# A change to a kernel

A Trainium2 kernel in raw Bass. Each change is traced through the code before it is run; then its result is given, and at the end why.

## The inputs

The reference program's inputs, by name, type and shape:

~~~text
x: float32 [128, 32, 256]
ctx_1024: float32 [128, 257, 256]
mask_1x1xSxS2_bk0: bool [1, 1, 32, 257]
L0_xattn_Wq: float32 [256, 256]
L0_xattn_bq: float32 [256]
L0_xattn_Wk: float32 [256, 256]
L0_xattn_bk: float32 [256]
L0_xattn_Wv: float32 [256, 256]
L0_xattn_bv: float32 [256]
L0_xattn_Wo: float32 [256, 256]
L0_xattn_bo: float32 [256]
L0_attn_W_in: float32 [256, 1024]
L0_attn_b_in: float32 [1024]
L0_attn_conv_w: float32 [512, 1, 4]
L0_attn_conv_b: float32 [512]
L0_attn_A: float32 [512, 16]
L0_attn_C: float32 [512, 16]
L0_attn_Dp: float32 [512]
L0_attn_W_out: float32 [512, 256]
L0_attn_b_out: float32 [256]
L0_ffn_gate_w: float32 [16, 256]
L0_ffn_e_bias: float32 [16]
L0_ffn_gate_proj: float32 [16, 128, 256]
L0_ffn_up_proj: float32 [16, 128, 256]
L0_ffn_down_proj: float32 [16, 256, 128]
L0_ffn_shared_gate_w: float32 [128, 256]
L0_ffn_shared_up_w: float32 [128, 256]
L0_ffn_shared_down_w: float32 [256, 128]
~~~

## The kernel

This version passes the check below. Parts that the changes do not touch are left out, as marked.

~~~python
import concourse.bass as bass
from concourse import mybir
from concourse.alu_op_type import AluOpType as ALU
from contextlib import ExitStack
F32 = mybir.dt.float32
F32R = mybir.dt.float32r
ACT = mybir.ActivationFunctionType
AX = mybir.AxisListType.X
P = 128
BATCH, SEQ, DM = 128, 32, 256
KEYS = 257
HEADS, DK = 16, 16
TOK = BATCH * SEQ
NT = TOK // P
CH = DM // P
BLK = 512
NB = TOK // BLK
TPB = BLK // P
BPB = BLK // SEQ
EI = 512
ECH = EI // P
# ... lines 22 to 26 left out
EPS = 1e-5
NEG = -3.0e38
SCALE = 0.25
PAIRS = BATCH // 2
PK = 2 * KEYS
WIN = 258
K_UNITS = tuple((lo, cols, o) for lo, cols in ((0, WIN), (WIN, PK - WIN)) for o in range(CH))
def wait(eng, sem, count):
    if isinstance(count, int) and count <= 0:
        return
    eng.wait_ge(sem, count)
class Chain:
    def __init__(self, eng, sem):
        self.eng, self.sem, self.base, self.n = eng, sem, 0, 0
    def at(self, base):
        self.base, self.n = base, 0
    def add(self, ins):
        self.n += 1
        ins.then_inc(self.sem, 1)
    def sync(self):
        wait(self.eng, self.sem, self.base + self.n)
    def link(self, ins):
        self.add(ins)
        self.sync()
def settle(nc, spot):
    nc.vector.memset(spot, 0.0)
def split_matmul(nc, out, lhs, rhs, start, stop, **kw):
    nc.tensor.matmul(out, lhs[0], rhs[0], start=start, stop=False, **kw)
    nc.tensor.matmul(out, lhs[1], rhs[0], start=False, stop=False, **kw)
    return nc.tensor.matmul(out, lhs[0], rhs[1], start=False, stop=stop, **kw)
class Mem:
    def __init__(self, nc, ctx, tag):
        self.nc, self.ctx, self.tag = nc, ctx, tag
    def sb(self, name, shape, dt=F32):
        return self.ctx.enter_context(self.nc.sbuf_tensor(f"{self.tag}_{name}", shape, dt))
    def ps(self, name, shape=(P, 512)):
        return self.ctx.enter_context(self.nc.psum_tensor(f"{self.tag}_{name}", list(shape), F32))
    def sem(self, name):
        return self.ctx.enter_context(self.nc.semaphore(f"{self.tag}_{name}"))
def inverse_deviation(nc, m, c):
    ve, sd = m.sb("ve", [P, NT]), m.sb("sd", [P, NT])
    var_ready, sqrt_ready, rstd_ready = m.sem("var_ready"), m.sem("sqrt_ready"), m.sem("rstd_ready")
    def on_dve(dve):
        nc.vector.tensor_scalar(ve[:, :], c["mv"][:, :, 1], EPS, None, ALU.add).then_inc(var_ready, 1)
        dve.wait_ge(sqrt_ready, 1)
        nc.vector.reciprocal(c["rstd"][:, :], sd[:, :]).then_inc(rstd_ready, 1)
        dve.wait_ge(rstd_ready, 1)
    def on_act(act):
# ... lines 75 to 155 stand in the diff
            ch.link(pool.affine_select(out=c["ident"][:, :], in_=c["ident"][:, :], compare_op=ALU.not_equal,
                                       fill=1.0, base=0, pattern=[[-1, P]], channel_multiplier=1))
            ch.link(pool.affine_select(out=c["head_rows"][:, :], in_=c["head_rows"][:, :], compare_op=ALU.is_ge,
# ... lines 159 to 161 left out
            for k, (tile, rows, n) in enumerate(((c["quarter"], SEQ, 4), (fours, 4, 16))):
                ch.link(pool.memset(tile[:, :], 1.0))
                ch.link(pool.affine_select(out=tile[:, :], in_=tile[:, :], compare_op=ALU.is_ge,
# ... lines 165 to 345 stand in the diff
        p_blk = m.sb("p_blk", [P, P])
        prob = m.sb("prob", [P, 2, 4, KEYS])
        least = [m.sb(f"least{i}", [P, 4]) for i in range(2)]
# ... lines 349 to 356 left out
        stats, mv_tile = m.sb("stats", [P, 6]), m.sb("mv_tile", [P, 2])
        sc = [m.ps(f"sc{i}") for i in range(4)]
        pj = [m.ps(f"pj{i}") for i in range(3)]
        k_bank = (2, 0, 1, 2)
        ob = m.ps("ob")
# ... lines 362 to 375 stand in the diff
                         ).then_inc(S[f"ctx_in{par}"], 16)
        def load_vw(sp, t):
            wait(sp, S["y_ready"], t)
            for half in range(2):
                for o in range(CH):
                    sp.dma_start(vw[half * 32 + o * 16:half * 32 + o * 16 + 16, :],
                                 a["vw"][bass.ds(t, 1), o * 32 + half * 16:o * 32 + half * 16 + 16, :].rearrange(
                                     "a p n -> (a p) n")).then_inc(S["vw_in"], 16)
        @block.sync
        def _(sp):
            with sp.Fori(0, PAIRS // 2 - 1) as j:
                load(sp, sp.snap(j * 2 + 2), 0)
                load(sp, sp.snap(j * 2 + 3), 1)
                load_vw(sp, j)
            load_vw(sp, NT - 1)
# ... lines 391 to 451 left out
                             c["query_of"][:, :], start=True, stop=True, tile_position=(0, 32 * par)
# ... lines 453 to 471 left out
                nc.tensor.matmul(yb, oT[:, ci, :], c["w_o"][:, ci, :], start=ci == 0, stop=False)
# ... lines 473 to 494 left out
        def _(pe):
# ... lines 496 to 508 left out
        def act_k(act, n, us):
            for u in us:
                lo, cols, o = K_UNITS[u]
                act.wait_ge(S["kp_ready"], n * 4 + u + 1)
                wait(act, S["s_ready"], n * 8)
                nc.scalar.activation(k[:, o, lo:lo + cols], pj[k_bank[u]][:, 0:cols], ACT.Identity,
                                     bias=c["b_qk"][:, 1, o:o + 1]).then_inc(S["k123_ready"], 1)
        def act_ctx(act, n, par):
            arrived(act, n, par)
            wait(act, S["vp_ready"], n * 2 - 2)
            nc.scalar.activation(ctx_hi[par][:, :, :], ctx_raw[par][:, :, :], ACT.Copy
                                 ).then_inc(S["ctx_hi_ready"], 1)
# ... lines 521 to 527 left out
        def act_pT(act, n, b):
            act.wait_ge(S["t_ready"], n * 4 + b * 2 + 1)
            wait(act, S["av_ready"], n * 2 + b - 1)
            nc.scalar.activation(pT[b][:, 0, :], sc[2 * b][:, :], ACT.Copy).then_inc(S["pT0_ready"], 1)
        def act_step(act, n, par, k_next=True):
# ... lines 533 to 537 left out
                act_k(act, n + 1, (1, 2, 3))
            act_pT(act, n, 0)
# ... lines 540 to 546 stand in the diff
            with act.Fori(0, PAIRS // 2 - 2) as j:
                turn[0] = j
# ... lines 549 to 552 left out
        def pool_ctx(pool, n, par):
            pool.wait_ge(S["ctx_hi_ready"], n + 1)
            nc.gpsimd.tensor_tensor(ctx_lo[par][:, :, :], ctx_raw[par][:, :, :], ctx_hi[par][:, :, :].bitcast(F32),
                                    ALU.subtract).then_inc(S["ctx_lo_ready"], 1)
# ... lines 557 to 562 left out
        def pool_q(pool, n, b):
            wait(pool, S["s_ready"], n * 8 - 4 + b * 4)
            q = c["q"][:, :, bass.ds((n * 2 + b) * SEQ, SEQ)]
            nc.gpsimd.tensor_tensor(q_now[b][:, :, :, :], q.unsqueeze(2).to_broadcast([P, CH, 2, SEQ]),
                                    c["odd_even"][:, :].unsqueeze(1).unsqueeze(3).to_broadcast([P, CH, 2, SEQ]),
                                    ALU.mult).then_inc(S["q_ready"], 1)
        def pool_step(pool, n, par, more=True):
# ... lines 570 to 572 left out
            if more:
                for b in range(2):
                    pool_q(pool, n + 1, b)
# ... lines 576 to 588 stand in the diff
                pool_step(pool, j * 2 + 2, 0)
                pool_step(pool, j * 2 + 3, 1)
            pool_step(pool, PAIRS - 2, 0)
            pool_step(pool, PAIRS - 1, 1, False)
        def dve_k(dve, n):
            lo, cols, o = K_UNITS[0]
            dve.wait_ge(S["kp_ready"], n * 4 + 1)
            wait(dve, S["s_ready"], n * 8)
            nc.vector.tensor_scalar(k[:, o, lo:lo + cols], pj[k_bank[0]][:, 0:cols], c["b_qk"][:, 1, o:o + 1], None, ALU.add
                                    ).then_inc(S["k0_ready"], 1)
# ... lines 599 to 615 left out
        def dve_inv(dve, n, b, h):
            dve.wait_ge(S["exp_ready"], n * 8 + b * 4 + 2 * h + 2)
            wait(dve, S["norm_ready"], n * 4 + b * 2 + h - 3)
            nc.vector.reciprocal(inv[b][:, 2 * h:2 * h + 2], total[b][:, 2 * h:2 * h + 2]).then_inc(S["inv_ready"], 1)
# ... lines 620 to 623 left out
        def dve_p_last(dve, n):
            dve.wait_ge(S["norm_ready"], n * 4 + 4)
            wait(dve, S["t_last_ready"], n)
            nc.vector.tensor_tensor(p_last[:, :, :],
                                    prob[:, :, :, KEYS - 1].rearrange("p b g -> p (b g)").unsqueeze(1).to_broadcast([P, 4, 8]),
                                    c["quarter"][:, :].unsqueeze(2).to_broadcast([P, 4, 8]), ALU.mult
                                    ).then_inc(S["p_last_ready"], 1)
# ... lines 631 to 637 stand in the diff
                                    last_ps[rows, :].unsqueeze(1).to_broadcast([32, 2, SEQ]),
                                    c["batch_rows"][rows, :].unsqueeze(2).to_broadcast([32, 2, SEQ]), ALU.mult
                                    ).then_inc(S["p_blk_ready"], 1)
        def dve_o(dve, ch, n, par, b):
            dve.wait_ge(S["av_ready"], n * 2 + 2)
            o = ob[:, b * P:(b + 1) * P].rearrange("p (g e q) -> p g e q", g=CH, e=2)
            ch.link(nc.vector.tensor_scalar(o_even[b][:, :, :], o[:, :, 0, :], c["odd_even"][:, 0:1], None, ALU.mult))
            if b == 0 and par == 0:
                wait(dve, S["y_ready"], n // 2 if isinstance(n, int) else turn[0] + 1)
            q0 = (par * 2 + b) * SEQ
            nc.vector.scalar_tensor_tensor(out=oT[:, :, q0:q0 + SEQ], in0=o[:, :, 1, :], scalar=c["odd_even"][:, 1:2],
                                           in1=o_even[b][:, :, :], op0=ALU.mult, op1=ALU.add
                                           ).then_inc(S["oT_ready"], 1)
# ... lines 651 to 666 left out
                ch.add(nc.vector.tensor_reduce(c["mv"][:, bass.ds(t, 1), :].rearrange("p a d -> p (a d)"),
                                               mv_tile[:, :].unsqueeze(2), AX, ALU.add))
        def dve_step(dve, ch, n, par, k_next=True):
# ... lines 670 to 722 left out
HTOK = TOK // HALF
HBATCH = BATCH // HALF
WG, WD = 2 * CH * P, DM
def recurrent(nc, a, c):
    with ExitStack() as ctx:
        m = Mem(nc, ctx, "rec")
        xT = [[m.sb(f"xT{k}{i}", [P, CH, BLK], F32R) for k in ("h", "l")] for i in range(2)]
        xn = m.sb("xn", [P, TPB * DM])
# ... lines 731 to 738 left out
        stats = [m.sb(f"stats{i}", [P, 6]) for i in range(2)]
# ... lines 740 to 742 left out
        tp, up = [yp[:, i, :] for i in range(CH)], yp[:, 2, 0:P]
        op = px + pz
        S = {k: m.sem(k) for k in ("xn_ready", "tp_ready", "hi_ready", "lo_ready", "proj_ready", "x_part", "conv_start",
                                   "padded", "conv_step", "conv_ready", "up_ready", "u_ready", "sum_ready", "h_ready",
                                   "A_zero", "z_ready", "sig_ready", "yp_ready", "dir_ready", "gated", "op_ready",
                                   "x_ready", "biased", "stat_step", "tap_bias_ready")}
        block = ctx.enter_context(nc.Block())
        rstd_dve, rstd_act = inverse_deviation(nc, m, c)
        w_in = [m.sem(f"w_in{i}") for i in range(CH)]
        w_raw = conv[:, ECH - 1, HTOK:].rearrange("p (c n) -> p c n", c=CH)
        rest_in, w_high, w_low = m.sem("rest_in"), m.sem("w_high"), m.sem("w_low")
# ... lines 754 to 775 left out
            def transposes(n):
                pe.wait_ge(S["xn_ready"], n + 1)
                wait(pe, S["hi_ready"], n * CH)
                wait(pe, S["lo_ready"], n * CH)
                for ci in range(CH):
                    for t in range(TPB):
                        last = nc.tensor.transpose(tp[ci][:, t * P:(t + 1) * P],
                                                   xn[:, t * DM + ci * P:t * DM + (ci + 1) * P], c["ident"][:, :])
                last.then_inc(S["tp_ready"], 1)
# ... lines 785 to 847 left out
            def high(n):
                for ci in range(CH):
                    act.wait_ge(S["tp_ready"], n + 1)
                    wait(act, S["z_ready"], (n - 1) * ECH)
                    nc.scalar.activation(xT[n % 2][0][:, ci, :], tp[ci], ACT.Copy).then_inc(S["hi_ready"], 1)
# ... lines 853 to 935 left out
        def _(dve):
            cv = c["cols"]
            def normalise(n):
                wait(dve, S["tp_ready"], n)
                for t in range(TPB):
                    ti = n * TPB + t
                    last = nc.vector.tensor_scalar(xn[:, t * DM:(t + 1) * DM], c["x_tok"][:, ti, :],
                                                   c["mv"][:, ti, 0:1], c["rstd"][:, ti:ti + 1], ALU.subtract, ALU.mult)
                last.then_inc(S["xn_ready"], 1)
            def low(n):
                for ci in range(CH):
                    dve.wait_ge(S["hi_ready"], n * CH + ci + 1)
                    hi, lo = xT[n % 2]
                    nc.vector.tensor_tensor(lo[:, ci, :], tp[ci], hi[:, ci, :].bitcast(F32), ALU.subtract
                                            ).then_inc(S["lo_ready"], 1)
            def convolution(g):
                for j in range(ECH):
# ... lines 953 to 960 left out
                    for i in range(TAPS - 1):
                        if i > 0:
                            dve.wait_ge(S["conv_step"], (g * ECH + j) * (TAPS - 2) + i)
                        ins = nc.vector.scalar_tensor_tensor(
# ... lines 965 to 1027 left out
        xn = [m.sb(f"xn{i}", [P, TPB * DM]) for i in range(2)]
# ... lines 1029 to 1033 left out
        norm = [m.sb(f"norm{i}", [P, NT]) for i in range(2)]
        weight = c["weight"][:, :, :]
        w_raw = c["w_raw"]
# ... lines 1037 to 1041 left out
        tp = [m.ps(f"tp{i}") for i in range(CH)]
# ... lines 1043 to 1046 left out
        S = {k: m.sem(k) for k in (
            "gw_in", "bias_in", "zeroed", "gw_ready", "xn_ready", "tp_ready", "hi_ready", "lo_ready", "lg_ready",
            "logT_ready", "tok_ready", "score_ready", "chain",
            "sg_ready", "su_ready", "s_act", "s_h", "s_hi", "s_lo", "s_y", "s_x",
            "w_in0", "w_in1", "w_hi_ready", "w_lo_first", "w_lo_ready", "g_ready", "u_ready", "act_ready", "h_ready",
            "h_hi_ready", "h_lo_ready", "y_ready", "x_ready", "stored", "shift_ready")}
        rstd_dve, rstd_act = inverse_deviation(nc, m, c)
        block = ctx.enter_context(nc.Block())
# ... lines 1055 to 1094 left out
            def transposes(b):
                pe.wait_ge(S["xn_ready"], b + 1)
                wait(pe, S["hi_ready"], b * CH)
                wait(pe, S["lo_ready"], b * CH)
                for ci in range(CH):
                    for t in range(TPB):
                        last = nc.tensor.transpose(tp[ci][:, t * P:(t + 1) * P],
                                                   xn[b % 2][:, t * DM + ci * P:t * DM + (ci + 1) * P], c["ident"][:, :])
                last.then_inc(S["tp_ready"], 1)
# ... lines 1104 to 1196 left out
            def normalise(b):
                wait(act, S["tp_ready"], b - 1)
                for t in range(TPB):
                    ti = b * TPB + t
                    last = nc.scalar.activation(xn[b % 2][:, t * DM:(t + 1) * DM], c["x_tok"][:, ti, :], ACT.Identity,
                                                bias=shift[:, ti:ti + 1], scale=c["rstd"][:, ti:ti + 1])
                last.then_inc(S["xn_ready"], 1)
            def high(b):
                act.wait_ge(S["tp_ready"], b + 1)
                for ci in range(CH):
                    nc.scalar.activation(xTh[:, ci, b * BLK:(b + 1) * BLK], tp[ci][:, :], ACT.Copy
                                         ).then_inc(S["hi_ready"], 1)
# ... lines 1209 to 1292 left out
            def low(i, ipar, slot):
                pool.wait_ge(S["h_hi_ready"], i + 1)
                nc.gpsimd.tensor_tensor(h_lo[slot][:, :], h[ipar][:, :], h_hi[slot][:, :].bitcast(F32), ALU.subtract
                                        ).then_inc(S["h_lo_ready"], 1)
            pool.memset(gw_raw[:, :, :], 0.0).then_inc(S["zeroed"], 1)
            nc.gpsimd.tensor_tensor(pick[:, :], c["ident"][:, 0:NE], c["ident"][:, 32:32 + NE], ALU.add
                                    ).then_inc(S["gw_ready"], 1)
# ... lines 1300 to 1324 left out
            def low(b):
                cols = slice(b * BLK, (b + 1) * BLK)
                for ci in range(CH):
                    dve.wait_ge(S["hi_ready"], b * CH + ci + 1)
                    tt(xTl[:, ci, cols], tp[ci][:, :], xTh[:, ci, cols].bitcast(F32), ALU.subtract
                       ).then_inc(S["lo_ready"], 1)
# ... lines 1331 to 1364 left out
            nc.vector.scalar_tensor_tensor(out=shift[:, :], in0=c["mv"][:, :, 0], scalar=-1.0, in1=c["rstd"][:, :],
                                           op0=ALU.mult, op1=ALU.mult).then_inc(S["shift_ready"], 1)
# ... lines 1367 to 1461 left out
def build(nc, a, out):
    with ExitStack() as ctx:
        m = Mem(nc, ctx, "g")
        c = {"x_tok": m.sb("x_tok", [P, NT, DM]), "mv": m.sb("mv", [P, NT, 2]), "rstd": m.sb("rstd", [P, NT]),
             "ident": m.sb("ident", [P, P])}
        with ExitStack() as actx:
            ma = Mem(nc, actx, "c")
            for name, shape, dt in (
                    ("head_rows", [P, 8], F32), ("odd_even", [P, 2], F32),
                    ("quarter", [P, 4], F32), ("query_of", [P, SEQ], F32), ("batch_rows", [64, 2], F32),
                    ("mask_add", [P, KEYS], F32), ("b_qk", [P, 2, CH], F32),
                    ("b_v", [P, CH], F32), ("b_o", [P, DM], F32), ("w_o", [P, CH, DM], F32),
# ... lines 1474 to 1485 stand in the diff
            for name, shape, dt in (
                    ("A", [P, ECH, 32], F32), ("C_T", [P, EI], F32), ("w_out", [P, ECH, DM], F32),
# ... lines 1488 to 1491 left out
        with ExitStack() as ectx:
            me = Mem(nc, ectx, "e")
            xTh, xTl = me.sb("xTh", [P, CH, TOK], F32R), me.sb("xTl", [P, CH, TOK], F32R)
            c["weight"] = me.sb("weight", [P, NT, NE])
            c["w_raw"] = [me.sb(f"w_raw{i}", [P, WG + WD]) for i in range(2)]
            moe(nc, a, c, xTh, xTl, out)
def kernel(**inputs):
# ... lines 1499 to 1507 left out
    arrays = {
# ... lines 1509 to 1511 left out
        "mask": padded_bytes(np.tile(f("mask_1x1xSxS2_bk0")[0, 0], (4, 1))),
# ... lines 1513 to 1535 left out
    a["vw"] = nc.dram_tensor("vw", (NT, 64, DM), F32, kind="Internal").ap()
# ... lines 1537 to 1540 left out
~~~

## The check

Each version is built for the chip and then run in the instruction-level simulator with its race detector on. The run must end, and the outputs must be finite and agree with the reference within bounds. A version can fail by a data race, a semaphore race, a deadlock, NaN or inf, wrong values, a read of memory that it has not written, or a refusal by the build. The simulator fills memory that was never written with NaN and refuses most reads of bytes that still belong to an earlier tile.

## Change 1, to the kernel above

~~~diff
--- before.py
+++ after.py
@@ -75,81 +75,176 @@
         act.wait_ge(var_ready, 1)
         nc.scalar.activation(sd[:, :], ve[:, :], ACT.Sqrt).then_inc(sqrt_ready, 1)
     return on_dve, on_act
-class NormStage:
-    def __init__(self, nc, m, c, xn, tp, xTh, xTl):
-        self.nc, self.c, self.xn, self.tp, self.xTh, self.xTl = nc, c, xn, tp, xTh, xTl
-        self.xn_ready, self.tp_ready = m.sem("xn_ready"), m.sem("tp_ready")
-        self.hi_ready, self.lo_ready = m.sem("hi_ready"), m.sem("lo_ready")
-    def normalise(self, dve, n):
-        c = self.c
-        wait(dve, self.tp_ready, n)
-        for t in range(TPB):
-            ti = n * TPB + t
-            last = self.nc.vector.tensor_scalar(
-                self.xn[:, t * DM:(t + 1) * DM], c["x_tok"][:, bass.ds(ti, 1), :].rearrange("p a d -> p (a d)"),
-                c["mv"][:, bass.ds(ti, 1), 0], c["rstd"][:, bass.ds(ti, 1)], ALU.subtract, ALU.mult)
-        last.then_inc(self.xn_ready, 1)
-    def transposes(self, pe, n):
-        pe.wait_ge(self.xn_ready, n + 1)
-        wait(pe, self.hi_ready, n * CH)
-        wait(pe, self.lo_ready, n * CH)
-        for ci in range(CH):
-            for t in range(TPB):
-                last = self.nc.tensor.transpose(self.tp[ci][:, t * P:(t + 1) * P],
-                                                self.xn[:, t * DM + ci * P:t * DM + (ci + 1) * P],
-                                                self.c["ident"][:, :])
-        last.then_inc(self.tp_ready, 1)
-    def high(self, act, n):
-        for ci in range(CH):
-            act.wait_ge(self.tp_ready, n + 1)
-            self.nc.scalar.activation(self.xTh[:, ci, bass.ds(n * BLK, BLK)], self.tp[ci][:, :], ACT.Copy
-                                      ).then_inc(self.hi_ready, 1)
-    def low(self, dve, n):
-        for ci in range(CH):
-            cols = bass.ds(n * BLK, BLK)
-            dve.wait_ge(self.hi_ready, n * CH + ci + 1)
-            self.nc.vector.tensor_tensor(self.xTl[:, ci, cols], self.tp[ci][:, :],
-                                         self.xTh[:, ci, cols].bitcast(F32), ALU.subtract
-                                         ).then_inc(self.lo_ready, 1)
-    def ready(self, pe, n):
-        pe.wait_ge(self.lo_ready, (n + 1) * CH)
-def set_up(nc, a, c):
+def front(nc, a, c):
     with ExitStack() as ctx:
-        m = Mem(nc, ctx, "set")
+        m = Mem(nc, ctx, "f")
         w_raw = m.sb("w_raw", [P, 3, CH, DM])
         mask_i = m.sb("mask_i", [P, KEYS], mybir.dt.int32)
         mask_f = m.sb("mask_f", [P, KEYS])
         keep = m.sb("keep", [P, 3])
         fours = m.sb("fours", [64, 16])
-        stats = m.sb("stats", [P, NT, 6])
-        x_in = [m.sem(f"x_in{i}") for i in range(4)]
+        eps, warm = m.sb("eps", [P, 1]), m.sb("warm", [P, 1])
+        stats, sd = m.sb("stats", [P, NT, 6]), m.sb("sd", [P, NT])
+        xn = [m.sb(f"xn{i}", [P, TPB * DM]) for i in range(2)]
+        xT = [[m.sb(f"xT{k}{i}", [P, CH, BLK], F32R) for k in ("h", "l")] for i in range(2)]
+        last_raw = m.sb("last_raw", [P, CH, BATCH])
+        last_hi, last_lo = m.sb("last_hi", [P, CH, BATCH], F32R), m.sb("last_lo", [P, CH, BATCH], F32R)
+        v_flat = m.sb("v_flat", [P, CH, BATCH])
+        v_blk = m.sb("v_blk", [P, CH, PAIRS, 2, 2, 4])
+        b_wide = m.sb("b_wide", [P, CH, P])
+        vw_sb = [m.sb(f"vw_sb{i}", [P, 2, DM]) for i in range(4)]
+        tp = [m.ps(f"tp{i}") for i in range(CH)]
+        qp = [m.ps(f"qp{i}") for i in range(CH)]
+        wp = [m.ps(f"wp{i}") for i in range(2)]
+        vp = m.ps("vp")
+        x_in = [m.sem(f"x_in{n}") for n in range(NB)]
         w_in = [m.sem(f"w_in{i}") for i in range(3)]
-        b_in, mask_in, w_high, w_low = m.sem("b_in"), m.sem("mask_in"), m.sem("w_high"), m.sem("w_low")
-        XT = NT // 4
-        made, chain, stat, aggr = m.sem("made"), m.sem("chain"), m.sem("stat"), m.sem("aggr")
+        vw_out = [m.sem(f"vw_out{i}") for i in range(4)]
+        S = {k: m.sem(k) for k in ("mask_in", "last_in", "o_in", "b_in", "ctx_in0", "made", "eps_made", "chain", "stat",
+                                   "aggr", "sd_ready", "rstd_ready", "w_high", "w_low", "last_hi_ready", "last_lo_ready",
+                                   "b_wide_ready", "v_ready", "v_flat_ready", "v_blk_ready", "b_o_ready", "xn_ready",
+                                   "tp_ready", "hi_ready", "lo_ready", "q_ready", "biased_q", "wp_ready", "vw_ready")}
+        W_ORDER = (2, 0, 1)
+        VALUES_AFTER = ((), (), (0, 1), (2,), (3,), (4,), (5, 6), ())
         block = ctx.enter_context(nc.Block())
         @block.sync
         def _(sp):
+            for n in range(NB):
+                sp.dma_start(c["x_tok"][:, n * TPB:(n + 1) * TPB, :],
+                             a["x"][n * BLK:(n + 1) * BLK, :].rearrange("(t p) d -> p t d", p=P)).then_inc(x_in[n], 16)
+            for i in range(2):
+                sp.dma_start(c["ctx_raw"][i][:, :, :], a["ctxT"][:, :, i * PK:(i + 1) * PK]
+                             ).then_inc(S["ctx_in0"] if i == 0 else c["ctx_in1"], 16)
+            for i in range(NB):
+                sp.wait_ge(S["vw_ready"], i + 1)
+                for o in range(CH):
+                    for h in range(2):
+                        sp.dma_start(a["vw"].rearrange("(t h) (o r) n -> h o r t n", h=2, o=CH)[h, o, :, 2 * i:2 * i + 2, :],
+                                     vw_sb[i % 4][64 * o + 32 * h:64 * o + 32 * h + 32, :, :]).then_inc(vw_out[i % 4], 16)
             for i in range(4):
-                sp.dma_start(c["x_tok"][:, i * XT:(i + 1) * XT, :],
-                             a["x"][i * XT * P:(i + 1) * XT * P, :].rearrange("(t p) d -> p t d", p=P)
-                             ).then_inc(x_in[i], 16)
+                sp.wait_ge(vw_out[i], NB // 4 * 64)
+        @block.tensor
+        def _(pe):
+            def transposes(n):
+                pe.wait_ge(S["xn_ready"], n + 1)
+                wait(pe, S["hi_ready"], n * CH)
+                wait(pe, S["lo_ready"], n * CH)
+                for ci in range(CH):
+                    for t in range(TPB):
+                        last = nc.tensor.transpose(tp[ci][:, t * P:(t + 1) * P],
+                                                   xn[n % 2][:, t * DM + ci * P:t * DM + (ci + 1) * P], c["ident"][:, :])
+                last.then_inc(S["tp_ready"], 1)
+            def last_values():
+                pe.wait_ge(S["w_low"], 1)
+                pe.wait_ge(S["last_lo_ready"], 1)
+                for o in range(CH):
+                    for ci in range(CH):
+                        split_matmul(nc, vp[:, o * P:(o + 1) * P], (c["wh"][:, 2, ci, o * P:(o + 1) * P],
+                                                                    c["wl"][:, 2, ci, o * P:(o + 1) * P]),
+                                     (last_hi[:, ci, :], last_lo[:, ci, :]), ci == 0, ci == CH - 1)
+                pe.wait_ge(S["o_in"], 16)
+                pe.wait_ge(S["b_wide_ready"], 1)
+                for ci in range(CH):
+                    last = nc.tensor.matmul(vp[:, DM:], b_wide[:, ci, :], c["w_o"][:, ci, :], start=ci == 0,
+                                            stop=ci == CH - 1)
+                last.then_inc(S["v_ready"], 1)
+            def block_of_queries(n):
+                pe.wait_ge(S["lo_ready"], (n + 1) * CH)
+                if n == 0:
+                    pe.wait_ge(S["w_low"], 2)
+                for o in range(CH):
+                    wait(pe, S["biased_q"], (n - 1) * CH + o + 1)
+                    for ci in range(CH):
+                        last = split_matmul(nc, qp[o][:, :], (c["wh"][:, 0, ci, o * P:(o + 1) * P],
+                                                              c["wl"][:, 0, ci, o * P:(o + 1) * P]),
+                                            (xT[n % 2][0][:, ci, :], xT[n % 2][1][:, ci, :]), ci == 0, ci == CH - 1)
+                    last.then_inc(S["q_ready"], 1)
+            def values_out(i):
+                pe.wait_ge(S["v_blk_ready"], CH * 2)
+                wait(pe, S["vw_ready"], i - 1)
+                for t in (2 * i, 2 * i + 1):
+                    for o in range(CH):
+                        last = nc.tensor.matmul(wp[i % 2][64 * o:64 * o + 64, (t % 2) * DM:(t % 2 + 1) * DM],
+                                                v_blk[:, o, 4 * t:4 * t + 4, :, :, :].rearrange("p x e b i -> p (x e b i)"),
+                                                c["w_o"][:, o, :], start=True, stop=True, tile_position=(0, 64 * o))
+                last.then_inc(S["wp_ready"], 1)
+            transposes(0)
+            last_values()
+            for n in range(NB):
+                if n + 1 < NB:
+                    transposes(n + 1)
+                if n == NB - 1:
+                    values_out(NB - 1)
+                block_of_queries(n)
+                for i in VALUES_AFTER[n]:
+                    values_out(i)
         @block.scalar
         def _(act):
-            for i, w in enumerate(("Wq", "Wk", "Wv")):
-                act.dma_start(w_raw[:, i, :, :], a[w].rearrange("(c p) n -> p c n", p=P)).then_inc(w_in[i], 16)
-            act.dma_start(mask_i[:, :], a["mask"]).then_inc(mask_in, 16)
-            act.dma_start(c["w_o"][:, :, :], a["Wo"].rearrange("(c p) n -> p c n", p=P)).then_inc(b_in, 16)
-            act.dma_start(c["b_qk"][:, :, :], a["b_qk"]).then_inc(b_in, 16)
-            act.dma_start(c["b_v"][:, :], a["b_v"]).then_inc(b_in, 16)
-            act.dma_start(c["b_o"][:, :], a["b_o"]).then_inc(b_in, 16)
-            for i in range(3):
+            act.dma_start(mask_i[:, :], a["mask"]).then_inc(S["mask_in"], 16)
+            act.dma_start(last_raw[:, :, :], a["ctx_lastT"]).then_inc(S["last_in"], 16)
+            for i in W_ORDER[:2]:
+                act.dma_start(w_raw[:, i, :, :], a[("Wq", "Wk", "Wv")[i]].rearrange("(c p) n -> p c n", p=P)
+                              ).then_inc(w_in[i], 16)
+            act.dma_start(c["b_v"][:, :], a["b_v"]).then_inc(S["b_in"], 16)
+            act.dma_start(c["w_o"][:, :, :], a["Wo"].rearrange("(c p) n -> p c n", p=P)).then_inc(S["o_in"], 16)
+            act.wait_ge(S["eps_made"], 1)
+            nc.scalar.activation(warm[:, :], eps[:, :], ACT.Sqrt)
+            act.dma_start(c["b_qk"][:, :, :], a["b_qk"]).then_inc(S["b_in"], 16)
+            act.dma_start(c["b_o"][:, :], a["b_o"]).then_inc(S["b_in"], 16)
+            act.dma_start(w_raw[:, 1, :, :], a["Wk"].rearrange("(c p) n -> p c n", p=P)).then_inc(w_in[1], 16)
+            def weight_high(i):
                 act.wait_ge(w_in[i], 16)
-                nc.scalar.activation(c["wh"][:, i, :, :], w_raw[:, i, :, :], ACT.Copy).then_inc(w_high, 1)
-            act.wait_ge(b_in, 64)
+                nc.scalar.activation(c["wh"][:, i, :, :], w_raw[:, i, :, :], ACT.Copy).then_inc(S["w_high"], 1)
+            def deviation(n):
+                act.wait_ge(S["aggr"], (n + 1) * TPB)
+                nc.scalar.activation(sd[:, n * TPB:(n + 1) * TPB], c["mv"][:, n * TPB:(n + 1) * TPB, 1], ACT.Sqrt,
+                                     bias=eps[:, :]).then_inc(S["sd_ready"], 1)
+            def high(n):
+                act.wait_ge(S["tp_ready"], n + 1)
+                wait(act, S["q_ready"], (n - 1) * CH)
+                for ci in range(CH):
+                    nc.scalar.activation(xT[n % 2][0][:, ci, :], tp[ci][:, :], ACT.Copy).then_inc(S["hi_ready"], 1)
+            def biased(n):
+                for o in range(CH):
+                    act.wait_ge(S["q_ready"], n * CH + o + 1)
+                    nc.scalar.activation(c["q"][:, o, n * BLK:(n + 1) * BLK], qp[o][:, :], ACT.Identity,
+                                         bias=c["b_qk"][:, 0, o:o + 1]).then_inc(S["biased_q"], 1)
+            def values_out(i):
+                act.wait_ge(S["wp_ready"], i + 1)
+                wait(act, vw_out[i % 4], i // 4 * 64)
+                nc.scalar.activation(vw_sb[i % 4][:, :, :].rearrange("p t n -> p (t n)"), wp[i % 2][:, :], ACT.Copy
+                                     ).then_inc(S["vw_ready"], 1)
+            act.wait_ge(S["last_in"], 16)
+            nc.scalar.activation(last_hi[:, :, :], last_raw[:, :, :], ACT.Copy).then_inc(S["last_hi_ready"], 1)
+            weight_high(W_ORDER[0])
+            deviation(0)
+            weight_high(W_ORDER[1])
+            high(0)
+            deviation(1)
+            act.wait_ge(S["v_ready"], 1)
+            nc.scalar.activation(v_flat[:, :, :].rearrange("p o b -> p (o b)"), vp[:, 0:DM], ACT.Copy
+                                 ).then_inc(S["v_flat_ready"], 1)
+            act.wait_ge(S["b_in"], 48)
+            for n in range(NB):
+                if n + 1 < NB:
+                    high(n + 1)
+                if n + 2 < NB:
+                    deviation(n + 2)
+                if n == 0:
+                    weight_high(W_ORDER[2])
+                if n == NB - 1:
+                    values_out(NB - 1)
+                    act.wait_ge(S["ctx_in0"], 16)
+                    nc.scalar.activation(c["ctx_hi"][0][:, :, :], c["ctx_raw"][0][:, :, :], ACT.Copy
+                                         ).then_inc(c["ctx_hi_ready"], 1)
+                    nc.scalar.activation(warm[:, :], eps[:, :], ACT.Exp)
+                biased(n)
+                for i in VALUES_AFTER[n]:
+                    values_out(i)
         @block.gpsimd
         def _(pool):
-            ch = Chain(pool, made)
+            ch = Chain(pool, S["made"])
+            pool.memset(eps[:, :], EPS).then_inc(S["eps_made"], 1)
             ch.add(pool.memset(c["ident"][:, :], 0.0))
             ch.add(pool.memset(c["head_rows"][:, :], 1.0))
             ch.sync()
@@ -165,181 +260,94 @@
                                            fill=0.0, base=0, pattern=[[-rows, n]], channel_multiplier=1))
                 ch.link(pool.affine_select(out=tile[:, :], in_=tile[:, :], compare_op=ALU.is_ge,
                                            fill=0.0, base=rows - 1, pattern=[[rows, n]], channel_multiplier=-1))
-            for i in range(3):
-                pool.wait_ge(w_high, i + 1)
+            def weight_low(k):
+                i = W_ORDER[k]
+                pool.wait_ge(S["w_high"], k + 1)
                 nc.gpsimd.tensor_tensor(c["wl"][:, i, :, :], w_raw[:, i, :, :], c["wh"][:, i, :, :].bitcast(F32),
-                                        ALU.subtract).then_inc(w_low, 1)
-            pool.wait_ge(w_low, 3)
-        @block.vector
-        def _(dve):
-            ch = Chain(dve, chain)
-            def aggregate(i):
-                dve.wait_ge(stat, (i + 1) * XT)
-                for t in range(i * XT, (i + 1) * XT):
-                    nc.vector.bn_aggr(c["mv"][:, t, :], stats[:, t, :]).then_inc(aggr, 1)
-            def mask():
-                dve.wait_ge(mask_in, 16)
-                ch.link(nc.vector.tensor_copy(mask_f[:, :], mask_i[:, :]))
-                ch.link(nc.vector.tensor_scalar(c["mask_add"][:, :], mask_f[:, :], -NEG, NEG, ALU.mult, ALU.add))
-                ch.link(nc.vector.reduce_sum(keep[:, 0:1], mask_f[:, :], AX))
-                ch.link(nc.vector.reciprocal(keep[:, 1:2], keep[:, 0:1]))
-                ch.link(nc.vector.tensor_scalar(keep[:, 2:3], keep[:, 1:2], 0.0, None, ALU.mult))
-                ch.link(nc.vector.tensor_scalar(c["mask_add"][:, :], c["mask_add"][:, :], keep[:, 2:3], None, ALU.add))
-                dve.wait_ge(made, 11)
-                ch.link(nc.vector.tensor_reduce(c["query_of"][:, :],
-                                                c["ident"][:, :].rearrange("p (k q) -> p q k", q=SEQ), AX, ALU.add))
-                ch.link(nc.vector.tensor_reduce(c["batch_rows"][:, :],
-                                                fours[:, :].rearrange("p (k b) -> p b k", b=2), AX, ALU.add))
-                ch.link(nc.vector.tensor_reduce(c["odd_even"][:, :],
-                                                c["head_rows"][:, :].rearrange("p (j e) -> p e j", e=2), AX, ALU.add))
-            for i in range(4):
-                dve.wait_ge(x_in[i], 16)
-                for t in range(i * XT, (i + 1) * XT):
-                    nc.vector.bn_stats(stats[:, t, :], c["x_tok"][:, t, :]).then_inc(stat, 1)
-                if i > 0:
-                    aggregate(i - 1)
-            mask()
-            aggregate(3)
-            dve.wait_ge(aggr, NT)
-def queries(nc, a, c, xTh, xTl):
-    with ExitStack() as ctx:
-        m = Mem(nc, ctx, "q")
-        qp = [m.ps(f"qp{i}") for i in range(2)]
-        vp = m.ps("vp")
-        rstd_dve, rstd_act = inverse_deviation(nc, m, c)
-        norm = NormStage(nc, m, c, m.sb("xn", [P, TPB * DM]), [m.ps(f"tp{i}") for i in range(CH)], xTh, xTl)
-        last_raw = m.sb("last_raw", [P, CH, BATCH])
-        last_hi, last_lo = m.sb("last_hi", [P, CH, BATCH], F32R), m.sb("last_lo", [P, CH, BATCH], F32R)
-        v_blk = m.sb("v_blk", [P, CH, PAIRS, 2, 2, 4])
-        vw_sb = [m.sb(f"vw_sb{i}", [P, 2, DM]) for i in range(2)]
-        wp = [m.ps(f"wp{i}") for i in range(2)]
-        b_wide = m.sb("b_wide", [P, CH, P])
-        S = {k: m.sem(k) for k in ("last_in", "ctx_in", "v_blk_ready", "last_hi_ready", "last_lo_ready", "v_ready",
-                                   "wp_ready", "vw_ready", "vw_out0", "vw_out1", "b_wide_ready", "b_o_ready")}
-        q_ready, biased_q, biased = m.sem("q_ready"), m.sem("biased_q"), m.sem("biased")
-        block = ctx.enter_context(nc.Block())
-        @block.tensor
-        def _(pe):
-            norm.transposes(pe, 0)
-            pe.wait_ge(S["last_lo_ready"], 1)
-            for o in range(CH):
-                for ci in range(CH):
-                    split_matmul(nc, vp[:, o * P:(o + 1) * P], (c["wh"][:, 2, ci, o * P:(o + 1) * P],
-                                                                c["wl"][:, 2, ci, o * P:(o + 1) * P]),
-                                 (last_hi[:, ci, :], last_lo[:, ci, :]), ci == 0, ci == CH - 1)
-            pe.wait_ge(S["b_wide_ready"], 1)
-            for ci in range(CH):
-                last = nc.tensor.matmul(vp[:, DM:], b_wide[:, ci, :], c["w_o"][:, ci, :], start=ci == 0,
-                                        stop=ci == CH - 1)
-            last.then_inc(S["v_ready"], 1)
-            def block_of_queries(n):
-                norm.ready(pe, n)
-                cols = bass.ds(n * BLK, BLK)
-                for o in range(CH):
-                    wait(pe, biased_q, (n - 1) * CH + o + 1)
-                    for ci in range(CH):
-                        last = split_matmul(nc, qp[o][:, :], (c["wh"][:, 0, ci, o * P:(o + 1) * P],
-                                                              c["wl"][:, 0, ci, o * P:(o + 1) * P]),
-                                            (xTh[:, ci, cols], xTl[:, ci, cols]), ci == 0, ci == CH - 1)
-                    last.then_inc(q_ready, 1)
-            def values_out(i):
-                pe.wait_ge(S["v_blk_ready"], CH * 2)
-                wait(pe, S["vw_ready"], i - 1)
-                for t in (2 * i, 2 * i + 1):
-                    for o in range(CH):
-                        last = nc.tensor.matmul(wp[i % 2][64 * o:64 * o + 64, (t % 2) * DM:(t % 2 + 1) * DM],
-                                                v_blk[:, o, 4 * t:4 * t + 4, :, :, :].rearrange("p x e b i -> p (x e b i)"),
-                                                c["w_o"][:, o, :], start=True, stop=True, tile_position=(0, 64 * o))
-                last.then_inc(S["wp_ready"], 1)
-            norm.transposes(pe, 1)
-            block_of_queries(0)
-            for i in range(NB):
-                values_out(i)
-            with pe.Fori(1, NB - 1) as n:
-                norm.transposes(pe, n + 1)
-                block_of_queries(n)
-            block_of_queries(NB - 1)
-        @block.scalar
-        def _(act):
-            def block_of_queries(n):
-                for o in range(CH):
-                    act.wait_ge(q_ready, n * CH + o + 1)
-                    nc.scalar.activation(c["q"][:, o, bass.ds(n * BLK, BLK)], qp[o][:, :], ACT.Identity,
-                                         bias=c["b_qk"][:, 0, o:o + 1]).then_inc(biased_q, 1)
-            def values_out(i):
-                act.wait_ge(S["wp_ready"], i + 1)
-                wait(act, S[f"vw_out{i % 2}"], i // 2 * 64)
-                nc.scalar.activation(vw_sb[i % 2][:, :, :].rearrange("p t n -> p (t n)"), wp[i % 2][:, :], ACT.Copy
-                                     ).then_inc(S["vw_ready"], 1)
-            rstd_act(act)
-            norm.high(act, 0)
-            norm.high(act, 1)
-            block_of_queries(0)
-            for i in range(NB):
-                values_out(i)
-            with act.Fori(1, NB - 1) as n:
-                norm.high(act, n + 1)
-                block_of_queries(n)
-            block_of_queries(NB - 1)
-        @block.sync
-        def _(sp):
-            sp.dma_start(last_raw[:, :, :], a["ctx_lastT"]).then_inc(S["last_in"], 16)
-            for i in range(2):
-                sp.dma_start(c["ctx_raw"][i][:, :, :], a["ctxT"][:, :, i * PK:(i + 1) * PK]).then_inc(S["ctx_in"], 16)
-            sp.wait_ge(S["ctx_in"], 32)
-            for i in range(NB):
-                sp.wait_ge(S["vw_ready"], i + 1)
-                for o in range(CH):
-                    for h in range(2):
-                        sp.dma_start(a["vw"].rearrange("(t h) (o r) n -> h o r t n", h=2, o=CH)[h, o, :, 2 * i:2 * i + 2, :],
-                                     vw_sb[i % 2][64 * o + 32 * h:64 * o + 32 * h + 32, :, :]).then_inc(S[f"vw_out{i % 2}"], 16)
-            for i in range(2):
-                sp.wait_ge(S[f"vw_out{i}"], NB // 2 * 64)
-        @block.vector
-        def _(dve):
-            rstd_dve(dve)
-            norm.normalise(dve, 0)
-            nc.vector.tensor_copy(b_wide[:, :, :], c["b_v"][:, :].unsqueeze(2).to_broadcast([P, CH, P])
-                                  ).then_inc(S["b_wide_ready"], 1)
-            dve.wait_ge(S["last_in"], 16)
-            nc.vector.tensor_copy(last_hi[:, :, :], last_raw[:, :, :]).then_inc(S["last_hi_ready"], 1)
-            dve.wait_ge(S["last_hi_ready"], 1)
-            nc.vector.tensor_tensor(last_lo[:, :, :], last_raw[:, :, :], last_hi[:, :, :].bitcast(F32), ALU.subtract
+                                        ALU.subtract).then_inc(S["w_low"], 1)
+            pool.wait_ge(S["last_hi_ready"], 1)
+            nc.gpsimd.tensor_tensor(last_lo[:, :, :], last_raw[:, :, :], last_hi[:, :, :].bitcast(F32), ALU.subtract
                                     ).then_inc(S["last_lo_ready"], 1)
-            norm.normalise(dve, 1)
-            norm.low(dve, 0)
-            dve.wait_ge(S["v_ready"], 1)
+            weight_low(0)
+            weight_low(1)
+            pool.wait_ge(S["b_in"], 48)
+            pool.tensor_copy(b_wide[:, :, :], c["b_v"][:, :].unsqueeze(2).to_broadcast([P, CH, P])
+                             ).then_inc(S["b_wide_ready"], 1)
+            pool.wait_ge(S["v_flat_ready"], 1)
             for o in range(CH):
                 for e in range(2):
                     heads = c["head_rows"][:, :].rearrange("p (i e) -> p e i", e=2)[:, e, :]
-                    nc.vector.tensor_tensor(
+                    nc.gpsimd.tensor_tensor(
                         v_blk[:, o, :, e, :, :],
-                        vp[:, o * P:(o + 1) * P].rearrange("p (x b) -> p x b", b=2).unsqueeze(3).to_broadcast([P, PAIRS, 2, 4]),
+                        v_flat[:, o, :].rearrange("p (x b) -> p x b", b=2).unsqueeze(3).to_broadcast([P, PAIRS, 2, 4]),
                         heads.unsqueeze(1).unsqueeze(1).to_broadcast([P, PAIRS, 2, 4]), ALU.mult
                         ).then_inc(S["v_blk_ready"], 1)
-            nc.vector.tensor_tensor(c["b_o"][:, :], vp[:, DM:], c["b_o"][:, :], ALU.add).then_inc(S["b_o_ready"], 1)
-            norm.normalise(dve, 2)
-            norm.low(dve, 1)
-            with dve.Fori(1, NB - 2) as n:
-                norm.normalise(dve, n + 2)
-                norm.low(dve, n + 1)
-            norm.low(dve, NB - 1)
-            dve.wait_ge(biased_q, NB * CH)
-        @block.gpsimd
-        def _(pool):
-            pool.wait_ge(S["b_o_ready"], 1)
-            with pool.Fori(0, NB) as n:
-                pool.wait_ge(norm.xn_ready, n + 1)
-                xb = c["x_tok"][:, bass.ds(n * TPB, TPB), :]
-                nc.gpsimd.tensor_tensor(xb, xb, c["b_o"][:, :].unsqueeze(1).to_broadcast([P, TPB, DM]), ALU.add
-                                        ).then_inc(biased, 1)
-            pool.wait_ge(biased, NB)
+            weight_low(2)
+            pool.wait_ge(c["ctx_hi_ready"], 1)
+            nc.gpsimd.tensor_tensor(c["ctx_lo"][0][:, :, :], c["ctx_raw"][0][:, :, :],
+                                    c["ctx_hi"][0][:, :, :].bitcast(F32), ALU.subtract).then_inc(c["ctx_lo_ready"], 1)
+            pool.wait_ge(S["w_low"], 3)
+        @block.vector
+        def _(dve):
+            ch = Chain(dve, S["chain"])
+            def statistics(n):
+                dve.wait_ge(x_in[n], 16)
+                for t in range(n * TPB, (n + 1) * TPB):
+                    nc.vector.bn_stats(stats[:, t, :], c["x_tok"][:, t, :]).then_inc(S["stat"], 1)
+                for t in range(n * TPB, (n + 1) * TPB):
+                    dve.wait_ge(S["stat"], t + 1)
+                    nc.vector.bn_aggr(c["mv"][:, t, :], stats[:, t, :]).then_inc(S["aggr"], 1)
+            def normalise(n):
+                wait(dve, S["tp_ready"], n - 1)
+                dve.wait_ge(S["sd_ready"], n + 1)
+                tiles = slice(n * TPB, (n + 1) * TPB)
+                nc.vector.reciprocal(c["rstd"][:, tiles], sd[:, tiles]).then_inc(S["rstd_ready"], 1)
+                dve.wait_ge(S["rstd_ready"], n + 1)
+                dve.wait_ge(S["aggr"], (n + 1) * TPB)
+                for t in range(TPB):
+                    ti = n * TPB + t
+                    last = nc.vector.tensor_scalar(xn[n % 2][:, t * DM:(t + 1) * DM], c["x_tok"][:, ti, :],
+                                                   c["mv"][:, ti, 0:1], c["rstd"][:, ti:ti + 1], ALU.subtract, ALU.mult)
+                last.then_inc(S["xn_ready"], 1)
+            def low(n):
+                for ci in range(CH):
+                    dve.wait_ge(S["hi_ready"], n * CH + ci + 1)
+                    nc.vector.tensor_tensor(xT[n % 2][1][:, ci, :], tp[ci][:, :], xT[n % 2][0][:, ci, :].bitcast(F32),
+                                            ALU.subtract).then_inc(S["lo_ready"], 1)
+            dve.wait_ge(S["made"], 11)
+            ch.add(nc.vector.tensor_reduce(c["query_of"][:, :], c["ident"][:, :].rearrange("p (k q) -> p q k", q=SEQ),
+                                           AX, ALU.add))
+            ch.add(nc.vector.tensor_reduce(c["batch_rows"][:, :], fours[:, :].rearrange("p (k b) -> p b k", b=2),
+                                           AX, ALU.add))
+            ch.add(nc.vector.tensor_reduce(c["odd_even"][:, :], c["head_rows"][:, :].rearrange("p (j e) -> p e j", e=2),
+                                           AX, ALU.add))
+            statistics(0)
+            normalise(0)
+            statistics(1)
+            for n in range(NB):
+                low(n)
+                if n + 1 < NB:
+                    normalise(n + 1)
+                if n == 0:
+                    dve.wait_ge(S["v_ready"], 1)
+                    dve.wait_ge(S["b_in"], 48)
+                    nc.vector.tensor_tensor(c["b_o"][:, :], vp[:, DM:], c["b_o"][:, :], ALU.add).then_inc(S["b_o_ready"], 1)
+                if n + 2 < NB:
+                    statistics(n + 2)
+            dve.wait_ge(S["mask_in"], 16)
+            ch.link(nc.vector.tensor_copy(mask_f[:, :], mask_i[:, :]))
+            ch.link(nc.vector.tensor_scalar(c["mask_add"][:, :], mask_f[:, :], -NEG, NEG, ALU.mult, ALU.add))
+            ch.link(nc.vector.reduce_sum(keep[:, 0:1], mask_f[:, :], AX))
+            ch.link(nc.vector.reciprocal(keep[:, 1:2], keep[:, 0:1]))
+            ch.link(nc.vector.tensor_scalar(keep[:, 2:3], keep[:, 1:2], 0.0, None, ALU.mult))
+            ch.link(nc.vector.tensor_scalar(c["mask_add"][:, :], c["mask_add"][:, :], keep[:, 2:3], None, ALU.add))
+            dve.wait_ge(S["rstd_ready"], NB)
+            dve.wait_ge(S["lo_ready"], NB * CH)
 def attention(nc, a, c):
     with ExitStack() as ctx:
         m = Mem(nc, ctx, "at")
         ctx_raw = c["ctx_raw"]
-        ctx_hi = [m.sb(f"ctx_hi{i}", [P, CH, PK], F32R) for i in range(2)]
-        ctx_lo = [m.sb(f"ctx_lo{i}", [P, CH, PK], F32R) for i in range(2)]
+        ctx_hi, ctx_lo = c["ctx_hi"], c["ctx_lo"]
         k = m.sb("k", [P, CH, PK])
         v_sb = [m.sb(f"v_sb{i}", [P, 2, 2, DM]) for i in range(2)]
         vw = m.sb("vw", [P, DM])
@@ -362,14 +370,15 @@
         yb = ob[:, DM:2 * DM]
         last_ps = ob[0:64, DM:DM + SEQ]
         S = {s: m.sem(s) for s in (
-            "ctx_in0", "ctx_in1", "ctx_hi_ready", "ctx_lo_ready", "vw_in", "p_zero", "p_last_ready", "p_blk_ready",
+            "ctx_in0", "vw_in", "p_zero", "p_last_ready", "p_blk_ready",
             "q_ready", "kp_ready", "k0_ready", "k123_ready", "vp_ready", "v0_ready", "v1_ready", "s_ready", "masked", "exp_ready", "inv_ready",
             "norm_ready", "t_ready", "t_last_ready", "pT0_ready", "pT1_ready",
             "av_ready", "oT_ready", "y_ready", "x_ready", "dve_chain")}
+        S["ctx_in1"], S["ctx_hi_ready"], S["ctx_lo_ready"] = c["ctx_in1"], c["ctx_hi_ready"], c["ctx_lo_ready"]
         block = ctx.enter_context(nc.Block())
         turn = [None]
         def arrived(eng, n, par):
-            wait(eng, S[f"ctx_in{par}"], (n // 2 if isinstance(n, int) else turn[0] + 2 - par) * 16)
+            wait(eng, S[f"ctx_in{par}"], ((n + par) // 2 if isinstance(n, int) else turn[0] + 2) * 16)
         def load(sp, n, par):
             wait(sp, S["ctx_lo_ready"], n - 1)
             sp.dma_start(ctx_raw[par][:, :, :], a["ctxT"][:, :, bass.ds(n * PK, PK)]
@@ -540,7 +549,6 @@
             act_pT(act, n, 1)
         @block.scalar
         def _(act):
-            act_ctx(act, 0, 0)
             act_k(act, 0, (1, 2, 3))
             act_step(act, 0, 0)
             act_step(act, 1, 1)
@@ -576,13 +584,14 @@
             pool_norm(pool, n, 1)
         @block.gpsimd
         def _(pool):
-            pool_ctx(pool, 0, 0)
+            for b in range(2):
+                pool_q(pool, 0, b)
             pool.memset(p_blk[:, :], 0.0).then_inc(S["p_zero"], 1)
-            pool.wait_ge(S["p_zero"], 1)
             pool.memset(vw[64:, :], 0.0).then_inc(S["p_zero"], 1)
             pool.wait_ge(S["p_zero"], 2)
-            for b in range(2):
-                pool_q(pool, 0, b)
+            pool.memset(p_blk[64:65, :], 1.0).then_inc(S["p_zero"], 1)
+            pool.tensor_copy(vw[64:65, :], c["b_o"][64:65, :]).then_inc(S["p_zero"], 1)
+            pool.wait_ge(S["p_zero"], 4)
             pool_step(pool, 0, 0)
             pool_step(pool, 1, 1)
             with pool.Fori(0, PAIRS // 2 - 2) as j:
@@ -631,7 +640,7 @@
         def dve_p_blk(dve, n, par):
             dve.wait_ge(S["t_last_ready"], n + 1)
             if par == 0:
-                dve.wait_ge(S["p_zero"], 2)
+                dve.wait_ge(S["p_zero"], 4)
                 wait(dve, S["y_ready"], n // 2 if isinstance(n, int) else turn[0] + 1)
             rows = slice(32 * par, 32 * par + 32)
             nc.vector.tensor_tensor(p_blk[rows, 64 * par:64 * par + 64].rearrange("p (b q) -> p b q", b=2),
@@ -1474,12 +1483,11 @@
                     ("wh", [P, 3, CH, DM], F32R), ("wl", [P, 3, CH, DM], F32R),
                     ("q", [P, CH, TOK], F32)):
                 c[name] = ma.sb(name, shape, dt)
-            c["ctx_raw"] = [ma.sb(f"ctx_raw{i}", [P, CH, PK]) for i in range(2)]
-            set_up(nc, a, c)
-            with ExitStack() as tctx:
-                mt = Mem(nc, tctx, "xt1")
-                xTh, xTl = mt.sb("xTh", [P, CH, TOK], F32R), mt.sb("xTl", [P, CH, TOK], F32R)
-                queries(nc, a, c, xTh, xTl)
+            for name, dt in (("ctx_raw", F32), ("ctx_hi", F32R), ("ctx_lo", F32R)):
+                c[name] = [ma.sb(f"{name}{i}", [P, CH, PK], dt) for i in range(2)]
+            for name in ("ctx_in1", "ctx_hi_ready", "ctx_lo_ready"):
+                c[name] = ma.sem(name)
+            front(nc, a, c)
             attention(nc, a, c)
         with ExitStack() as rctx:
             mr = Mem(nc, rctx, "r")
~~~

### Trace

1. Hunks in order.
- `NormStage`, `set_up` and `queries` give way to `front`, one Block with new SBUF buffers, seven PSUM banks (tp0-1, qp0-1, wp0-1, vp), and semaphores `x_in`, `w_in`, `vw_out` and S.
- Pool, DVE and ACT parts are rewritten. `b_o` is no longer added to `x_tok`.
- Attention takes `ctx_hi`, `ctx_lo` and three semaphores from `c`, and `arrived` changes its count.
- `act_ctx(0)` and `pool_ctx(0)` go. Pool puts 1.0 in `p_blk[64:65]` and `b_o` in `vw[64:65]`. `dve_p_blk` waits for 4.
- `build` allocates the ctx tiles and semaphores and calls `front`.

2. Can start-up deadlock? DVE `statistics(0)` gives aggr 4. ACT, after `weight_high(2)`, runs `deviation(0)`, so sd_ready is 1. DVE `normalise(0)` gives xn_ready 1, PE `transposes(0)` gives tp_ready 1, and ACT `high(0)` gives hi_ready 2. `deviation(1)` needs aggr 8, and `statistics(1)` precedes `low(0)` on DVE. PE `last_values` needs w_low 1, last_lo and b_wide. Pool reaches b_wide after `weight_low(1)`, which needs w_high 2, and ACT issues that before `v_ready`. b_in reaches 48 from b_v, b_qk and b_o. No cycle appears.

3. Steady trips.
- n=1: `high(2)` waits tp_ready 3 and q_ready 2. PE `transposes(2)` needs xn_ready 3, hi 4 and lo 4. DVE does `low(1)` and then `normalise(2)` with sd_ready 3, which ACT produced at n=0. It moves.
- n=4: `high(5)` waits q_ready 8, so `block_of_queries(3)` has finished reading `xT[1]`. `low(5)` follows hi_ready 11 and 12 and inherits that order.
- n=7: PE runs `values_out(7)` before `block_of_queries(7)`. ACT runs `values_out(7)` before `biased(7)`. The orders agree.

4. Is any buffer overwritten early? `normalise(n)` writes `xn[n % 2]` after tp_ready n-1, which means `transposes(n-2)` is complete. `qp[o]` is rewritten after `biased_q` (n-1)*2+o+1. `wp[i % 2]` is rewritten after vw_ready i-1. `vw_sb[i % 4]` at i=4 waits vw_out[0] >= 64, four DMAs of 16 each; the final wait is 128. The second group on a semaphore is issued only after that wait, so no mixed count can satisfy it.

5. Same-engine reads after writes on DVE, which the Trainium skill (VectorE: DVE Perf Modes) says are not safe by issue order: `bn_aggr` waits stat t+1, `normalise` waits `rstd_ready` and `aggr`, and the mask operations use `ch.link`. The three opening `ch.add` reductions read Pool data after made 11. All are guarded.

6. PSUM banks. `low` reads `tp[ci]` only after ACT's `hi_ready` for that ci, so ACT is then on the other bank.

The vp bank is different. After `v_ready`, ACT reads `vp[:, 0:DM]` and DVE reads `vp[:, DM:]`. DVE waits `v_ready` and `b_in`, not `v_flat_ready`, so the two reads are unordered. The Trainium skill (PSUM — Partial Sum Buffer) says a ScalarE read and a VectorE read of one bank and quadrant collide even at disjoint columns. On the chip that is a real hazard. In the check, though, the columns are disjoint and neither access writes, so a detector looking for a conflicting pair has no shared byte. Whether it also flags two readers of one bank is not shown. This stays open as the main risk.

7. Who orders the final `biased(7)`? The removed `dve.wait_ge(biased_q, NB * CH)` has no successor; PE sees only up to 14. Those instructions read banks 2 and 3, later `sc2` and `sc3`, and write q columns from 3584, read by `pool_q` at pair 56. `pool_q(0)` reads columns 0 to 63, covered by Pool's own wait on `ctx_hi_ready` in `front`, whose increment ACT issues after `biased(0)`. Scores need k, and ACT's part of k comes from later instructions on ACT, a strict FIFO queue. Pool's waits on `ctx_hi_ready` likewise follow newer ACT work before pair 56. PE's exact score wait is left out. The consumers appear ordered.

8. `b_o` in place: DVE adds at n=0, and `b_o_ready` has no waiter. DVE ends on lo_ready 16, incremented by later DVE instructions, before Pool copies row 64 in attention. `b_wide` broadcasts over 128 output rows, so row 64 holds the same sum as any other row.

9. New bias row. Pool clears `p_blk` and `vw[64:]`, waits p_zero 2, writes row 64 of each, and waits 4. DVE waits p_zero 4 at pair 0, before `p_blk_ready`. DVE writes only rows 0 to 63, and `load_vw` also stops at row 63, so row 64 survives. The clearing of `vw[64:]` in the passing code indicates the y matmul contracts all 128 rows; that line is left out. Partition 64 is a quadrant start.

10. Context counts. `ctx_in1` already holds 16 from front. For n=1: (1+1)//2*16 = 16. For n=3: 32, the second load. In the loop, n=2j+3 needs j+2 loads and the code gives `turn[0] + 2`. For par 0 the semaphore is fresh: n=2 gives 16, and n=2j+4 gives j+2. `ctx_hi_ready` and `ctx_lo_ready` carry 1 from front, replacing the removed pair 0. `load(2)` waits ctx_lo_ready 1, which follows both readers of `ctx_raw[0]`. Load 3 waits 2, so the first `ctx_in1` wait has already been met.

11. Legality and first writers. Pool reads `v_flat` in SBUF, not vp. `eps` is written by Pool and awaited through `eps_made`. `warm` is written twice on ACT; `v_ready` between them depends on later ACT work. Exp of 1e-5 is finite. Front's buffers are about 55 KiB over roughly 108 KiB of longer-lived ones, well inside SBUF, and seven banks of eight are used. `v_blk` readers wait 4, matching four increments.

12. Weighing. Counts, buffer turns and the moved bias all close on printed waits. Two places remain. The riskier is the pair of unordered reads of vp, a collision by the chip's rule but two reads of disjoint bytes. The lesser is the unawaited `biased(7)`, ordered through later ACT increments. The riskiest new access that does close is the row-64 write, closed by `dve.wait_ge(S["p_zero"], 4)`. The forecast is a pass, with a bank conflict on vp as the most likely way to be wrong.

Verdict before the run: it passes the check (chance of passing: 63 in 100).

### Result

The version failed with a data race.

~~~text
PsumBankConflict: PSUM bank conflict (core 0): DVE READ(f_vp) and the earlier Activation READ(f_vp) both use PSUM bank 6, partitions 0-31, and nothing orders them: the earlier instruction is Activation instruction #18 and engine DVE is only synchronized with Activation instructions through #17.
Prior Instruction I-404 : ACT Activation wait:S[f_v_ready]>=1 out=[dt.float32@f_v_flat_set:[[256, 128], [1, 256]]] in=[dt.float32@f_vp_set:[[512, 128], [1, 256]], 0, 1, 0] func=ActivationFunctionType.Copy  update:S[f_v_flat_ready]++1
Current Instruction I-600 : DVE TensorTensor wait:S[f_b_in]>=48 out=[dt.float32@c_b_o_set:[[256, 128], [1, 256]]] in=[dt.float32@f_vp_set+256:[[512, 128], [1, 256]], dt.float32@c_b_o_set:[[256, 128], [1, 256]]] op=AluOpType.add  update:S[f_b_o_ready]++1
~~~

## Trying a fix

Step 6 found this: the earlier `Activation READ(f_vp)` is the `v_flat` copy, I-404, and the `DVE READ(f_vp)` is the `b_o` add, I-600, in bank 6. DVE must wait for `v_flat_ready`, whose increment follows both the copy and `v_ready`.

~~~diff
--- before.py
+++ after.py
@@ -330,5 +330,5 @@
                     normalise(n + 1)
                 if n == 0:
-                    dve.wait_ge(S["v_ready"], 1)
+                    dve.wait_ge(S["v_flat_ready"], 1)
                     dve.wait_ge(S["b_in"], 48)
                     nc.vector.tensor_tensor(c["b_o"][:, :], vp[:, DM:], c["b_o"][:, :], ALU.add).then_inc(S["b_o_ready"], 1)
~~~

The add now starts after the ACT copy has finished, and through it after the PE writes of `vp`. No cycle is added: `deviation(1)` precedes the copy on ACT, `normalise(1)` precedes the wait on DVE, and `v_ready` needs only work issued before these points. Counts and space are unchanged. A second fault may have been hidden, most likely at the hand-over to attention after the unawaited `biased(7)`. A pass is more likely than not. Chance of passing: 77 in 100.

The patched version failed with a data race.

~~~text
RaceCondition: Serialization hazard (Pool instruction with Q7 core 4 writing SBUF partitions 64-79 then Pool instruction with Q7 core 0 writing SBUF partitions 64-79): the earlier instruction is Pool instruction #30 and engine Pool is only synchronized with Pool instructions through #27 when the current instruction issues; two Q7 cores both reading, or both writing, the same 16 SBUF partitions at the same time can corrupt data and hang the Pool engine (seen on trn2 hardware). Make the Pool engine wait for the earlier instruction's completion before it issues the current one.
Earlier instruction:
I-2115 :  PL Memset out=[dt.float32@at_p_blk_set:[[128, 128], [1, 128]]] mode=Const constant=0  update:S[at_p_zero]++1
Current instruction:
I-2116 :  PL Memset out=[dt.float32@at_vw_set+16384:[[256, 64], [1, 256]]] mode=Const constant=0  update:S[at_p_zero]++1
~~~

### A second try, on top of the first

The `vp` report is gone, so the first cause held; this second fault was hidden behind it. The message pairs I-2115, `pool.memset(p_blk[:, :], 0.0)`, with I-2116, `pool.memset(vw[64:, :], 0.0)`. Cores are counted from the operand's start partition: for `p_blk`, starting at 0, core 4 writes partitions 64-79; for `vw[64:]`, starting at 64, core 0 writes them. Pool has awaited itself only through #27. The two `pool_q` calls are likely #28 and #29, and the `p_blk` memset is #30. The change deleted `pool.wait_ge(S["p_zero"], 1)` between the memsets. The repair must await #30 there, so that line returns. The row-64 writes both start at 64, after the wait for 2, and the wait for 4 precedes `pool_step`, so no other printed place repeats the slip.

~~~diff
--- before.py
+++ after.py
@@ -588,4 +588,5 @@
                 pool_q(pool, 0, b)
             pool.memset(p_blk[:, :], 0.0).then_inc(S["p_zero"], 1)
+            pool.wait_ge(S["p_zero"], 1)
             pool.memset(vw[64:, :], 0.0).then_inc(S["p_zero"], 1)
             pool.wait_ge(S["p_zero"], 2)
~~~

The `p_blk` memset itself raises `p_zero` to 1, so the wait cannot deadlock. Its completion also follows the two earlier `pool_q` instructions on all cores. The three later increments are issued after this wait and cannot disturb its count; the waits for 2 and 4 keep theirs. No space is added. The remaining risk is a third hidden fault later in attention, such as around `biased(7)` or the bias row's use in left-out lines. A pass is likely. Chance of passing: 80 in 100.

The patched version passed the check.

The last run confirms both waits together; the patched version was not run on a chip. The run of the first patch had already shown the `vp` report gone, and the run of the second found no fault behind the `p_zero` wait. The patch cures both faults and keeps the change. It gives up the overlap of ACT's copy with DVE's add, and that of the two Pool memsets. The forecast in the first try placed a hidden fault most likely near `biased(7)`; no run reported one there.

## Why change 1 failed

Two rules decide the case. The first stands in the message and on the Trainium skill's page PSUM — Partial Sum Buffer: two engines may not be in one bank and quadrant at once, reads against reads included, whatever the columns. In the earlier kernel `queries` had DVE do both reads of `vp`, for `v_blk` and for `c["b_o"]`, so one in-order engine was the protection.

The second stands in the second message: two Q7 cores may not both read, or both write, the same 16 partitions at the same time. The Pool queue's order does not keep the cores apart, so a memset starting at partition 64 needs a completion wait after one that starts at 0 and also writes those partitions. The deleted `pool.wait_ge(S["p_zero"], 1)` was that protection.

A chip is exposed to both. The PSUM page measured ScalarE-read against VectorE-read raising `PSUM_COLLISION` and returning wrong data when the accesses overlap, and the second message says its hazard was seen on trn2. Whether these accesses overlap in time was not run.

The trace in hindsight. Step 6 had the pair, the missing wait and the page's rule, then discounted them: "a detector looking for a conflicting pair has no shared byte". It left open whether two readers are flagged, but nothing printed supports a detector that compares bytes. The rule just cited goes by bank and quadrant, so two slices of one 512-column tensor conflict as they stand.

Step 12 repeated the error by calling the accesses "two reads of disjoint bytes" and forecasting a pass. It did rank the pair as the riskier place, but under the rule that step 6 had cited the unordered pair should have made the forecast a failure.

Step 6 also never compared with the removed code, where DVE alone read `vp`.

Step 9 read the new Pool lines for values and final counts, and passed over the deleted wait between the two memsets. Step 12 then said that "the moved bias all close on printed waits", which the second run refuted.

The lesser worry in step 7, the unawaited `biased(7)`, is unchanged in the patched version, and the check did not object there. The buffer turns and DMA counts in steps 3, 4 and 10 recount correctly.

To carry over. When a change moves one of two PSUM reads to another engine, look for a wait on the other reader's completion, not only the producer's. Disjoint columns of one bank and quadrant, and reads alone, do not excuse its absence. When it deletes a wait between two Pool instructions, compare their start partitions: different starts can put two cores on the same 16 partitions, even in different tensors.
